# A change to a kernel

A Trainium2 kernel in raw Bass for eight cores. Each change is traced through the code before it is run; then its result is given, and at the end why.

## The inputs

From the reference program:

~~~python
kernel_name = 'mk_sandwich_d1_jaxref_1024_717a54'
~~~

The reference program's inputs, by name, type and shape, before any split over the cores:

~~~text
L0_attn_x: float32 [8, 4096, 1024]
L0_attn_norm1_w: float32 [1024]
L0_attn_norm1_b: float32 [1024]
L0_attn_gate_w: float32 [1024, 2048]
L0_attn_gate_b: float32 [2048]
L0_attn_state_w: float32 [1024, 1024]
L0_attn_state_b: float32 [1024]
L0_attn_out_w: float32 [1024, 1024]
L0_attn_out_b: float32 [1024]
L0_attn_norm2_w: float32 [1024]
L0_attn_norm2_b: float32 [1024]
L0_attn_mlp_w1: float32 [1024, 4096]
L0_attn_mlp_b1: float32 [4096]
L0_attn_mlp_w2: float32 [4096, 1024]
L0_attn_mlp_b2: float32 [1024]
L0_ffn_router_w: float32 [1024, 8]
L0_ffn_router_b: float32 [8]
L0_ffn_sw1: float32 [1024, 2048]
L0_ffn_sb1: float32 [2048]
L0_ffn_sw2: float32 [2048, 1024]
L0_ffn_sb2: float32 [1024]
L0_ffn_rw1: float32 [8, 1024, 2048]
L0_ffn_rb1: float32 [8, 2048]
L0_ffn_rw2: float32 [8, 2048, 1024]
L0_ffn_rb2: float32 [8, 1024]
~~~

## The kernel

This version passes the check below. Parts that the changes do not touch are left out, as marked.

~~~python
import numpy as np
from contextlib import ExitStack
import concourse.bass as bass
import concourse.mybir as mybir
from concourse.bass_utils import run_bass_kernel_spmd
F32 = mybir.dt.float32
BF16 = mybir.dt.bfloat16
I32 = mybir.dt.int32
AF = mybir.ActivationFunctionType
ALU = mybir.AluOpType
AX = mybir.AxisListType
D = 1024
DC = 8
TT = 512
TC = 4
HM = 4096
HF = 2048
# ... lines 18 to 41 stand in the diff
    dx = nc.dram_tensor("x", [S, D], F32, kind="ExternalInput")
    dy = nc.dram_tensor("y", [S, D], F32, kind="ExternalOutput")
# ... lines 44 to 57 left out
    d_id = nc.dram_tensor("ident_f32", [128, 128], F32, kind="ExternalInput")
    d_bconst = nc.dram_tensor("bconst", [128, 512], BF16, kind="ExternalInput")
    d_slot0 = nc.dram_tensor("slot0", [NSL, 2], I32, kind="ExternalInput")
# ... lines 61 to 67 stand in the diff
    ec1 = [nc.dram_tensor(f"ec1{h}", [NE * 128, 8192], BF16, kind="Internal") for h in "ab"]
    ec2 = [nc.dram_tensor(f"ec2{h}", [NE * 128, 8192], BF16, kind="Internal") for h in "ab"]
    sc1 = nc.dram_tensor("sc1", [128, 8 * HF], BF16, kind="Internal")
    sc2 = nc.dram_tensor("sc2", [128, 16 * D], BF16, kind="Internal")
    yd = nc.dram_tensor("yd", [NT, 128, 4096], BF16, kind="Internal")
    x1d = nc.dram_tensor("x1d", [S, D], F32, kind="Internal")
# ... lines 74 to 78 left out
    sb = lambda n, s, d=F32: ctx.enter_context(nc.sbuf_tensor(n, s, d))
    ident = sb("ident", [128, 128])
    bconst = sb("bconst_s", [128, 512], BF16)
    identb, tri, ones128 = bconst[:, 0:128], bconst[:, 128:256], bconst[:, 256:384]
    ones_b = bconst[0:1, 256:384]
    iotas = sb("iotas_s", [128, 64])
    IO_E, IO_E4, IO_P, IO_J = 0, 8, 16, 20
    rowsb = sb("rowsb", [1, 2048 + 16], BF16)
    rb2all = sb("rb2all", [NE + 1, 1024], BF16)
    w2kT = sb("w2kT", [NE + 1, S], BF16)
    routw = sb("routw", [128, 64], BF16)
    colsb = sb("colsb", [128, 128])
    CB_STATE, CB_GATE, CB_MLP1, CB_SB1 = 0, 8, 24, 56
# ... lines 92 to 95 left out
    hcol = sb("hcol", [128, 16])
    stx = sb("stx", [128, 48])
# ... lines 98 to 103 stand in the diff
    r01 = sb("r01", [128, 8])
    rr = sb("rr", [128, 4])
# ... lines 106 to 113 left out
    tmp = sb("tmp", [128, 32])
    w2k = sb("w2k", [128, 32])
    mb = sb("mb", [128, 32], BF16)
    runb = sb("runb", [128, 8])
# ... lines 118 to 134 left out
    at = lambda n, off, s, d=F32: nc.alloc_sbuf_tensor_at(n, s, d, offset=A0 + off * K)
    GW = at("GW", 0, [128, 16384], BF16)
    STW = at("STW", 32, [128, 8192], BF16)
    X0 = [at("X0a", 48, [128, 4096]), at("X0b", 64, [128, 4096])]
    Ftn = at("Ftn", 80, [128, 4096])
# ... lines 140 to 144 left out
    DR = [at(f"DR{i}", 144 + 2 * i, [128, 512]) for i in range(2)]
    Bys = [at(f"Bys{i}", 152 + 8 * i, [128, 4096], BF16) for i in range(2)]
# ... lines 147 to 160 stand in the diff
           [at("EW1ba", 48, [128, 8192], BF16), at("EW1bb", 64, [128, 8192], BF16)]]
    EW2 = [[at("EW2aa", 32, [128, 8192], BF16), at("EW2ab", 112, [128, 8192], BF16)],
# ... lines 163 to 165 left out
    RB = [at(f"RB{i}", 148 + i, [128, 16]) for i in range(2)]
    HE = [at(f"HE{i}", 152 + 8 * i, [128, 16 * GT], BF16) for i in range(2)]
# ... lines 168 to 170 left out
    HS = [at("HS0", 32, [128, 8192], BF16), at("HS1", 112, [128, 8192], BF16)]
    AC = [at(f"AC{i}", 80 + 4 * i, [128, D]) for i in range(4)]
# ... lines 173 to 186 stand in the diff
        c_pt0 c_pt1 c_pt2 c_xg0 c_xg1 c_w10a c_w10b c_w11a c_w11b c_w20a c_w20b c_w21a c_w21b
        c_f1a c_f1b c_f2a c_f2b
# ... lines 189 to 191 left out
    sm = {n: ctx.enter_context(nc.semaphore(n)) for n in names}
# ... lines 193 to 197 left out
    rows_t = lambda d, t: d.ap()[t * TT:(t + 1) * TT, :].rearrange("(tc p) f -> p tc f", p=128)
    fold = lambda buf: buf[:, :].rearrange("p (tc f) -> p tc f", f=D)
    chunk = lambda d, c: d.ap()[c * 128:(c + 1) * 128, :]
    on = lambda ap: bass.IndirectOffsetOnAxis(ap=ap, axis=0)
# ... lines 202 to 213 stand in the diff
    convs = [(ec[h].ap()[e * 128:(e + 1) * 128, :].rearrange("p (c n) -> p c n", n=1024),
              kcn(dw["rw1"].ap()[e], 0, h * 1024, 1024) if ec is ec1 else kcn(dw["rw2"].ap()[e], h * 1024, 0, 1024))
             for e in range(NE) for ec in (ec1, ec2) for h in range(2)]
# ... lines 217 to 221 left out
    def sync_program(q):
        q.dma_start(ident[:, :], d_id.ap()).then_inc(sm["c_id"], 16)
        q.dma_start(fold(X0[0]), rows_t(dx, 0)).then_inc(c_x[0], 16)
# ... lines 225 to 231 left out
        q.dma_start(Bys[0][:, 0:2 * D].bitcast(F32), dw["state_b"].ap()).then_inc(sm["c_sb"], 16)
        q.dma_start(sld.ap(), d_slot0.ap()).then_inc(sm["c_sl0"], 16)
        for t in range(NT):
            if t + 2 < NT:
                q.wait_ge(sm["v_tn"], t + 1)
                q.dma_start(fold(X0[t % 2]), rows_t(dx, t + 2)).then_inc(c_x[t % 2], 16)
            else:
                q.wait_ge(sm["v_tn"], t + 1)
                q.dma_start(fold(M[t % 2]), rows_t(dx, t % 2)).then_inc(sm[f"c_m{t % 2}"], 16)
            if t >= 1:
                q.wait_ge(sm["v_scan"], 8 * t)
# ... lines 243 to 303 stand in the diff
                q.wait_ge(sm["p_sh"], 16 * (t - 1))
            q.dma_start(XL[t % 2][:, :], xtd.ap()[t]).then_inc(sm[f"c_xl{t % 2}"], 16)
# ... lines 306 to 343 left out
    def gpsimd_program(g):
        def cast(i):
            dst, source = convs[i]
            g.dma_start(dst, source).then_inc(sm[f"c_cv{i // 4}"], 16)
# ... lines 348 to 365 left out
        for t in range(NT - 1):
            g.wait_ge(sm["p_state"], 16 * t + 1)
            if t < 2:
                for i in range(9 * t, 9 * t + 9):
                    src, k0, n0 = man[i]
                    g.dma_start(wcache.ap()[i].rearrange("p (c n) -> p c n", n=512),
                                kcn(dw[src].ap(), k0, n0, 512)).then_inc(sm["c_rc"], 16)
# ... lines 373 to 377 left out
        def scatter_ids(t):
            g.wait_ge(sm["v_idx"], t + 1)
            for n in range(TC * t, TC * t + TC):
                for i in range(2):
# ... lines 382 to 395 stand in the diff
        bound = g.to_reg(NE * 128 - 1)
        g.wait_ge(sm["c_sca"], 16 * 8 * NT)
# ... lines 398 to 417 left out
        def load_first(j, h):
# ... lines 419 to 425 stand in the diff
        def load_second(j, h):
            if j < 2:
                g.wait_ge(sm["v_tn4"], NT)
                g.wait_ge(sm["c_x1"], 16 * NT)
# ... lines 430 to 475 left out
    def tensor_program(pe):
        def piece(kind, t, i):
            g = RIDX[(kind, t, i)]
            pe.wait_ge(sm[f"c_r{g % NR}"], 16 * (g // NR + 1))
            return RS[g % NR]
# ... lines 481 to 515 left out
        def state(t, fo):
# ... lines 517 to 521 left out
            for which in range(2):
# ... lines 523 to 528 left out
                for kc in range(DC):
                    c0 = kc * 1024 + fo * 128
                    ins = pe.matmul(BK(4 + (2 * fo + which) % 4), STW[:, c0:c0 + 128],
# ... lines 532 to 605 stand in the diff
            pe.wait_ge(sm["v_fin"], 4 * (t + 1))
            for tc in range(TC):
                for kc in range(DC):
                    pe.matmul(BK(3)[:, tc * 8:tc * 8 + 8], xT[:, kc * 512 + tc * 128: kc * 512 + (tc + 1) * 128],
                              routw[:, kc * 8:(kc + 1) * 8], start=(kc == 0), stop=False)
                ins = pe.matmul(BK(3)[:, tc * 8:tc * 8 + 8], ones_b, rowsb[0:1, 2048:2048 + 8],
# ... lines 612 to 632 stand in the diff
        for fc in range(DC):
            tr1(0, fc)
        for t in range(NT):
# ... lines 636 to 642 left out
            for fo in range(8):
# ... lines 644 to 646 left out
                    tr1(t + 1, 5 + 2 * fo)
# ... lines 648 to 675 stand in the diff
        weights_t(NT - 1)
        tensor_experts(pe)
        tensor_shared(pe)
    def tensor_experts(pe):
        def transposed(j):
# ... lines 681 to 684 left out
            for q in range(2):
                if j >= 1:
                    pe.wait_ge(sm["a_he"], 16 * (j - 1) + 13 + q)
                for kk in range(4):
                    for h in range(2):
                        ins = pe.transpose(BKB(q)[:, kk * GT + h * 128:kk * GT + (h + 1) * 128],
# ... lines 691 to 734 left out
    def tensor_shared(pe):
# ... lines 736 to 749 left out
        for t in range(NT):
# ... lines 751 to 753 left out
            for tc in range(TC):
                for fh in range(2):
                    n = 8 * t + 2 * tc + fh
                    bk = 4 + n % 4
# ... lines 758 to 762 left out
                    pe.matmul(BK(bk), w2kT[:, t * TT + tc * 128:t * TT + (tc + 1) * 128],
                              rb2all[:, fh * 512:(fh + 1) * 512], start=False, stop=True).then_inc(sm["p_sw2"], 1)
    def scalar_program(s):
        def xnf(t, fc):
            s.wait_ge(sm["p_tr1"], 8 * t + fc + 1)
            s.activation(XNF[:, fc * 512:(fc + 1) * 512], BK(fc % 4), AF.Identity,
                         scale=colsb[:, CB_N1W + fc:CB_N1W + fc + 1],
                         bias=colsb[:, CB_N1B + fc:CB_N1B + fc + 1]).then_inc(sm["a_xnf"], 1)
# ... lines 771 to 785 stand in the diff
            xnf(0, fc)
        for t in range(NT):
            for fo in range(8):
                s.wait_ge(sm["p_gate"], 16 * t + fo + 1)
                s.activation(BK(fo % 4), BK(fo % 4), AF.Silu,
                             bias=colsb[:, CB_GATE + fo:CB_GATE + fo + 1]).then_inc(sm["a_silu"], 1)
            for fo in range(8):
                s.wait_ge(sm["p_gate"], 16 * t + 8 + fo + 1)
                s.activation(Bgg[:, fo * 512:(fo + 1) * 512], BK(fo % 4), AF.Silu,
                             bias=colsb[:, CB_GATE + 8 + fo:CB_GATE + 8 + fo + 1]).then_inc(sm["a_gg"], 1)
# ... lines 796 to 798 left out
            else:
                s.wait_ge(sm["v_scan"], 8 * t)
            s.activation(dtmp[:, :], BK(7), AF.Exp, bias=bbar[:, 0:1])
            s.drain()
            s.activation(drep[:, :], dtmp[:, :], AF.Ln, bias=1.0).then_inc(sm["a_ds"], 1)
            s.drain()
            s.activation(darep[:, :], drep[:, :], AF.Exp, scale=-1.0).then_inc(sm["a_da"], 1)
            if t + 1 < NT:
                s.wait_ge(sm["v_xg"], 8 * (t + 1))
# ... lines 808 to 828 stand in the diff
            if j >= 2:
                s.wait_ge(sm["p_e2"], 4 * (j - 1))
            for hc in range(16):
                s.wait_ge(sm["p_e1"], 16 * j + hc + 1)
                s.activation(HE[par][:, hc * GT:(hc + 1) * GT], BK(hc % 4)[:, 0:GT], AF.Gelu,
                             bias=RB[par][:, hc:hc + 1]).then_inc(sm["a_he"], 1)
        for t in range(NT):
            for hc in range(16):
                s.wait_ge(sm["p_sh"], 16 * t + hc + 1)
# ... lines 838 to 843 left out
    def vector_program(v):
        def newton(dst, var, n):
            v.tensor_scalar(nv[:, 0:n], var, EPS, None, ALU.add)
            v.drain()
            v.tensor_scalar(ni[:, 0:n], nv[:, 0:n].bitcast(I32), 1, None, ALU.logical_shift_right)
            v.drain()
            v.tensor_scalar(dst.bitcast(I32), ni[:, 0:n], -1.0, 1597463007.0, ALU.mult, ALU.add)
            v.drain()
            for _ in range(3):
                v.scalar_tensor_tensor(nt_[:, 0:n], dst, -0.5, dst, ALU.mult, ALU.mult)
                v.drain()
                v.tensor_tensor(nt_[:, 0:n], nt_[:, 0:n], nv[:, 0:n], ALU.mult)
                v.drain()
                v.scalar_tensor_tensor(dst, nt_[:, 0:n], 1.5, dst, ALU.add, ALU.mult)
                v.drain()
        def stats(src, st, mv):
            for tc in range(TC):
                for h in range(2):
                    v.bn_stats(st[:, tc * 12 + 6 * h: tc * 12 + 6 * h + 6],
                               src[:, tc * 1024 + 512 * h: tc * 1024 + 512 * (h + 1)])
            v.drain()
            aggregate(st, mv)
        def aggregate(st, mv):
            for tc in range(TC):
                v.bn_aggr(mv[:, tc * 2:tc * 2 + 2], st[:, tc * 12:tc * 12 + 12])
            v.drain()
        def normed(dst, src, mean, scale):
            for tc in range(TC):
                ins = v.tensor_scalar(dst[:, tc * 1024:(tc + 1) * 1024], src[:, tc * 1024:(tc + 1) * 1024],
                                      mean[tc], scale[tc], ALU.subtract, ALU.mult)
            return ins
        cols4 = lambda buf, c0, step=1: [buf[:, c0 + step * tc:c0 + step * tc + 1] for tc in range(TC)]
# ... lines 876 to 900 left out
        def normed0(t):
            if t >= 1:
                v.wait_ge(sm["p_tr1"], 8 * t)
            normed(Ftn, X0[t % 2], cols4(mean0, TC * t), cols4(r01, 4 * (t % 2))).then_inc(sm["v_tn"], 1)
        def to_bf16(t, fc):
# ... lines 906 to 966 stand in the diff
        v.memset(rb2all[:, :], 0.0)
# ... lines 968 to 972 left out
        for fc in range(DC):
            to_bf16(0, fc)
        for t in range(NT):
# ... lines 976 to 997 left out
            if t + 2 < NT:
# ... lines 999 to 1004 stand in the diff
                    if t >= 2:
# ... lines 1006 to 1011 stand in the diff
                                       ALU.add, ALU.mult).then_inc(sm["v_u"], 1)
                v.wait_ge(sm["p_state"], 16 * t + 2 * fo + 2)
                v.drain()
                v.scalar_tensor_tensor(DR[fo % 2][:, :], BK(4 + (2 * fo + 1) % 4), bias, UR[fo % 2][:, :],
                                       ALU.add, ALU.mult).then_inc(sm["v_dbu"], 1)
# ... lines 1017 to 1022 left out
                v.tensor_tensor_scan(Bys[par][:, fo * 512:(fo + 1) * 512], darep[:, :], DR[fo % 2][:, :], init,
                                     ALU.mult, ALU.add).then_inc(sm["v_scan"], 1)
            v.drain()
# ... lines 1026 to 1048 stand in the diff
        vector_tables(v)
        vector_experts(v)
        vector_shared(v, newton)
    def vector_routing(v):
        g3 = lambda buf: buf[:, 0:32].rearrange("p (c e) -> p c e", e=NE)
        per_c = lambda buf, c0: buf[:, c0:c0 + TC].unsqueeze(2).to_broadcast([128, TC, NE])
        per_e = lambda buf, c0: buf[:, c0:c0 + NE].unsqueeze(1).to_broadcast([128, TC, NE])
# ... lines 1056 to 1066 left out
        def logits_max(t):
            lg = BK(3)[:, 0:32].rearrange("p (c e) -> p c e", e=NE)
            v.wait_ge(sm["p_rt"], t + 1)
            v.reduce_max(smr[:, 0:4], lg, axis=AX.X)
            v.drain()
            v.tensor_tensor(g3(px), lg, per_c(smr, 0), ALU.subtract).then_inc(sm["v_sub"], 1)
        def routed(t):
            w1c = wts[:, TC * t:TC * t + TC]
            w2c = wts[:, NCH + TC * t:NCH + TC * t + TC]
            v.wait_ge(sm["a_exp"], t + 1)
            v.reduce_sum(smr[:, 4:8], g3(px), axis=AX.X)
            v.drain()
            v.reciprocal(smr[:, 8:12], smr[:, 4:8])
            v.drain()
            v.tensor_tensor(g3(px), g3(px), per_c(smr, 8), ALU.mult)
            v.drain()
            first_of_max(px, w1c, tmp, oh1)
            v.scalar_tensor_tensor(px[:, :], oh1[:, :], -2.0, px[:, :], ALU.mult, ALU.add)
            v.drain()
            first_of_max(px, w2c, tmp, oh2)
            v.tensor_tensor(mb[:, :], oh1[:, :], oh2[:, :], ALU.add).then_inc(sm["v_mb"], 1)
            if t >= 1:
                v.wait_ge(sm["p_wt"], t)
            v.tensor_tensor(g3(w2k), g3(oh1), w1c.unsqueeze(2).to_broadcast([128, TC, NE]), ALU.mult)
            v.tensor_tensor(g3(tmp), g3(oh2), w2c.unsqueeze(2).to_broadcast([128, TC, NE]), ALU.mult)
# ... lines 1092 to 1102 stand in the diff
            v.reduce_sum(smr[:, 16:20], g3(oh1), axis=AX.X)
            v.reduce_sum(smr[:, 20:24], g3(oh2), axis=AX.X)
            v.drain()
            v.tensor_copy(ridx[:, TC * t:TC * t + TC], smr[:, 16:20])
            v.tensor_copy(ridx[:, NCH + TC * t:NCH + TC * t + TC], smr[:, 20:24]).then_inc(sm["v_idx"], 1)
# ... lines 1108 to 1252 left out
def kernel(**inputs):
    S = inputs["L0_attn_x"].shape[1]
# ... lines 1255 to 1260 left out
~~~

## The check

Each version is built for the chip and then run in the instruction-level simulator with its race detector on. The run must end, and the outputs must be finite and agree with the reference within bounds. A version can fail by a data race, a semaphore race, a deadlock, NaN or inf, wrong values, a read of memory that it has not written, or a refusal by the build. The simulator fills memory that was never written with NaN and refuses most reads of bytes that still belong to an earlier tile.

## Change 1, to the kernel above

~~~diff
--- before.py
+++ after.py
@@ -18,24 +18,28 @@
 NE = 8
 EPS = 1e-5
 GT = 256
-NR = 5
+NR = 4
 FAR = 1 << 20
 def _ring_pieces():
     man = [("out_w", 0, nh * 512) for nh in range(2)]
     man += [("mlp_w1", 0, q * 512) for q in range(8)]
     man += [("mlp_w2", kq * 1024, fh * 512) for fh in range(2) for kq in range(4)]
     return man
-def _ring_order(NT):
+def _ring_order(NP):
     order = [("out", 0, nh) for nh in range(2)]
-    for t in range(NT):
-        order += [("mlp1", t, q) for q in range(8)]
-        if t + 1 < NT:
-            order += [("out", t + 1, nh) for nh in range(2)]
-        order += [("mlp2", t, i) for i in range(8)]
+    for p in range(NP):
+        order += [("mlp1", p, q) for q in range(4)]
+        order += [("mlp2", p, i) for i in (0, 1, 4, 5)]
+        order += [("mlp1", p, q) for q in (4, 5)]
+        if p + 1 < NP:
+            order += [("out", p + 1, nh) for nh in range(2)]
+        order += [("mlp1", p, q) for q in (6, 7)]
+        order += [("mlp2", p, i) for i in (2, 3, 6, 7)]
     return order
 def build(S):
     NT = S // TT
     NCH = S // 128
+    NP = NT // 2
     NG = (2 * S) // GT + NE - 1
     NSL = NE * S + NG * GT
     nc = bass.Bass("TRN2", target_bir_lowering=False)
@@ -61,7 +65,7 @@
     d_pairs = nc.dram_tensor("pairs", [128, 4 * NCH], I32, kind="ExternalInput")
     d_iota = nc.dram_tensor("iotas", [128, 64], F32, kind="ExternalInput")
     man = _ring_pieces()
-    ring = _ring_order(NT)
+    ring = _ring_order(NP)
     RIDX = {k: g for g, k in enumerate(ring)}
     NPIECE = len(man)
     wcache = nc.dram_tensor("wcache", [NPIECE, 128, 4096], BF16, kind="Internal")
@@ -98,6 +102,11 @@
     sta = sb("sta", [128, 48])
     mvx = sb("mvx", [128, 8])
     mva = sb("mva", [128, 8])
+    stb = sb("stb", [128, 48])
+    sty = sb("sty", [128, 48])
+    stz = sb("stz", [128, 48])
+    mvb = sb("mvb", [128, 8])
+    rn = [sb(f"rn{i}", [128, 4]) for i in range(2)]
     mean0 = sb("mean0", [128, NCH])
     r0 = sb("r0", [128, NCH])
     r1 = sb("r1", [128, 4])
@@ -147,14 +156,16 @@
     drep = at("drep", 168, [128, 512])
     darep = at("darep", 170, [128, 512])
     dtmp = at("dtmp", 172, [128, 512])
-    RS = [at(f"RS{i}", 8 * i if i < 4 else 112, [128, 4096], BF16) for i in range(NR)]
+    RS = [at(f"RS{i}", 8 * i, [128, 4096], BF16) for i in range(NR)]
     H1 = [at("H1a", 32, [128, 8192], BF16), at("H1b", 136, [128, 8192], BF16)]
-    M = [at("M0", 48, [128, 4096]), at("M1", 64, [128, 4096])]
-    XB = at("XB", 96, [128, 4096])
-    x2T = at("x2T", 120, [128, 4096], BF16)
+    M = [at(f"M{i}", o, [128, 4096]) for i, o in enumerate((48, 64, 96, 152))]
+    Ftn2 = at("Ftn2", 80, [128, 4096])
+    XB = [at("XB", 80, [128, 4096]), at("XBz", 48, [128, 4096])]
+    x2T = [at("x2Ta", 112, [128, 4096], BF16), at("x2Tb", 120, [128, 4096], BF16)]
     xT = at("xT", 128, [128, 4096], BF16)
-    ysL = [at(f"ysL{i}", 152 + 8 * i, [128, 4096], BF16) for i in range(2)]
     tn4 = at("tn4", 168, [128, 4096], BF16)
+    ys0 = [at("ys0a", 152, [128, 4096], BF16), at("ys0b", 112, [128, 4096], BF16)]
+    ysn = [at("ysna", 128, [128, 4096], BF16), at("ysnb", 168, [128, 4096], BF16)]
     t3 = at("t3", 152, [128, NG * 8])
     t4 = at("t4", 154, [128, NG * 8])
     EW1 = [[at("EW1aa", 0, [128, 8192], BF16), at("EW1ab", 16, [128, 8192], BF16)],
@@ -173,14 +184,16 @@
     XR = [at(f"XR{i}", 96 + 4 * i, [128, D]) for i in range(3)]
     GA = [at(f"GA{i}", o, [128, D]) for i, o in enumerate((108, 128, 132, 136, 140, 144, 168, 172))]
     XL = [at("XL0", 160, [128, 4096], BF16), at("XL1", 152, [128, 4096], BF16)]
-    h1 = lambda c, o0, o1: H1[c // 16][:, (c % 16) * 512 + o0:(c % 16) * 512 + o1]
+    h1 = lambda side, c, o0, o1: H1[side][:, (c % 16) * 512 + o0:(c % 16) * 512 + o1]
+    xb = lambda t: XB[1] if t == NT - 1 else XB[0]
+    ysl = lambda t: ys0[t] if t < 2 else ysn[t % 2]
     psum = ctx.enter_context(nc.psum_tensor("pall", [128, 4096], F32))
     BK = lambda i: psum[:, 512 * i:512 * (i + 1)]
     BKB = lambda i: psum[:, 512 * i:512 * (i + 1)].bitcast(BF16)
     names = """c_id c_col c_qb c_qgb c_sl0 c_g0 c_g1 c_g2 c_g3 c_s0 c_s1 c_x0 c_x1l c_ys0 c_ys1
-        c_rc c_r0 c_r1 c_r2 c_r3 c_r4 c_m0 c_m1 c_xb c_yl0 c_yl1 c_x1 c_xn c_xt c_sca c_sb
+        c_rc c_r0 c_r1 c_r2 c_r3 c_m0 c_m1 c_m2 c_m3 c_xb c_xbz c_yl0 c_yl1 c_x1 c_xn c_xt c_sca c_sb
         c_cv0 c_cv1 c_cv2 c_cv3 c_cv4 c_cv5 c_cv6 c_cv7 c_cv8
-        p_tr1 p_gate p_delta p_state p_out p_tr2 p_h1 p_m2k p_mlp p_tr3 p_rt p_rank p_wt
+        p_tr1 p_gate p_delta p_state p_out p_tr2 p_h1 p_mlp p_tr3 p_rt p_rank p_wt
         a_xnf a_silu a_gg a_ds a_da a_x2 a_h1 a_exp a_wt
         v_bbar v_wbar v_tn v_xnb v_xg v_u v_dbu v_scan v_mid v_tn2 v_bout v_x1 v_tn4 v_fin
         v_sub v_mb v_w2k v_idx v_one v_tab0 v_tab
@@ -202,12 +215,12 @@
     kcn = lambda d, r0_, c0, n: d[r0_:r0_ + 1024, c0:c0 + n].rearrange("(c p) n -> p c n", p=128)
     PNO = {"out": 0, "mlp1": 2, "mlp2": 10}
     def piece_used(g):
-        kind, t, i = ring[g]
+        kind, p, i = ring[g]
         if kind == "out":
-            return sm["p_out"], 8 * t + 4 * i + 4
+            return sm["p_out"], 16 * p + 8 + 4 * i + 4
         if kind == "mlp1":
-            return sm["p_h1"], 32 * t + 4 * i + 4
-        return sm["p_m2k"], 8 * t + i + 1
+            return sm["p_h1"], 64 * p + 8 * i + 8
+        return sm["p_mlp"], 32 * p + 16 * (i % 4 // 2) + 8 + 4 * (i // 4) + 4
     cols = [(CB_STATE, "state_b_c", 8), (CB_GATE, "gate_b_c", 16), (CB_MLP1, "mlp_b1_c", 32), (CB_SB1, "sb1_c", 16),
             (CB_N1W, "n1w_c", 8), (CB_N1B, "n1b_c", 8), (CB_N2W, "n2w_c", 8), (CB_N2B, "n2b_c", 8)]
     NQB, NCOL, NQGB = 16 * 3, 16 * len(cols), 16 * 6
@@ -243,61 +256,81 @@
                 q.dma_start(yd.ap()[t - 1], Bys[(t - 1) % 2][:, :]).then_inc(sm[f"c_ys{(t - 1) % 2}"], 16)
         q.wait_ge(sm["c_ys0"], 16 * (NT // 2))
         q.wait_ge(sm["v_xg"], 8 * (NT - 1) + 1)
-        q.dma_start(ysL[0][:, :], yd.ap()[0]).then_inc(sm["c_yl0"], 16)
+        q.dma_start(ysl(0)[:, :], yd.ap()[0]).then_inc(sm["c_yl0"], 16)
         q.wait_ge(sm["c_rc"], 16 * NPIECE)
-        for g, (kind, t, i) in enumerate(ring):
+        for g, (kind, p, i) in enumerate(ring):
             if g == 0:
                 q.wait_ge(sm["p_gate"], 16 * NT)
-            elif g == NR - 1:
-                q.wait_ge(sm["p_delta"], NT)
             if g >= NR:
                 q.wait_ge(*piece_used(g - NR))
             q.dma_start(RS[g % NR][:, :], wcache.ap()[PNO[kind] + i]).then_inc(sm[f"c_r{g % NR}"], 16)
-            if g == NR - 1:
-                q.wait_ge(sm["v_xg"], 8 * NT)
-                q.dma_start(fold(XB), rows_t(dx, 0)).then_inc(sm["c_xb"], 16)
-            elif g == NR + 1:
-                q.wait_ge(sm["v_scan"], 8 * NT)
-                q.dma_start(yd.ap()[NT - 1], Bys[1][:, :]).then_inc(sm["c_ys1"], 16)
-                q.wait_ge(sm["c_ys1"], 16 * (NT // 2))
-                q.dma_start(ysL[1][:, :], yd.ap()[1]).then_inc(sm["c_yl1"], 16)
+            if g == 1:
+                q.wait_ge(sm["p_delta"], NT)
+                q.wait_ge(sm["c_ys1"], 16)
+                q.dma_start(ysl(1)[:, :], yd.ap()[1]).then_inc(sm["c_yl1"], 16)
             if g >= NR:
                 moves(q, *ring[g - NR])
         sync_last(q)
-    def moves(q, kind, t, i):
-        if kind == "out" and i == 1 and t >= 1 and t + 1 < NT:
-            q.wait_ge(sm["p_out"], 8 * t + 8)
-            q.dma_start(ysL[(t + 1) % 2][:, :], yd.ap()[t + 1]).then_inc(sm[f"c_yl{(t + 1) % 2}"], 16)
-        if kind == "mlp1" and t >= 1 and i == 2:
-            leave_x1(q, t - 1)
-        if kind == "mlp1" and t >= 1 and i == 4:
-            leave_norm(q, t - 1)
-        if kind == "mlp1" and t >= 1 and i == 7:
-            leave_xt(q, t - 1)
+    def moves(q, kind, p, i):
+        a, b = 2 * p, 2 * p + 1
+        if kind == "mlp1" and i == 0 and p == 0:
+            q.wait_ge(sm["v_scan"], 8 * NT)
+            q.dma_start(yd.ap()[NT - 1], Bys[1][:, :]).then_inc(sm["c_ys1"], 16)
+            q.wait_ge(sm["v_xg"], 8 * NT)
+            q.dma_start(fold(M[2]), rows_t(dx, 2)).then_inc(sm["c_m2"], 16)
+            q.wait_ge(sm["c_ys1"], 16 * (NT // 2))
+            q.wait_ge(sm["p_out"], 8)
+            q.dma_start(fold(M[3]), rows_t(dx, 3)).then_inc(sm["c_m3"], 16)
+        if kind == "mlp1" and i == 0 and p >= 1:
+            leave_x1(q, a - 2)
+        if kind == "mlp1" and i == 1 and p >= 1:
+            leave_norm(q, a - 2)
+        if kind == "mlp1" and i == 3:
+            if p >= 1:
+                leave_xt(q, a - 2)
+                leave_x1(q, b - 2)
+                leave_norm(q, b - 2)
+                leave_xt(q, b - 2)
+            if p + 1 < NP:
+                if p >= 1:
+                    q.wait_ge(sm["c_xn"], 16 * a)
+                    q.wait_ge(sm["p_tr3"], 4 * a)
+                q.dma_start(ysl(b + 2)[:, :], yd.ap()[b + 2]).then_inc(sm["c_yl1"], 16)
+                if p >= 1:
+                    q.wait_ge(sm["c_xt"], 16 * a)
+                    q.wait_ge(sm["p_rt"], a)
+                q.dma_start(ysl(a + 2)[:, :], yd.ap()[a + 2]).then_inc(sm["c_yl0"], 16)
+        if kind == "mlp1" and i == 7:
+            if p + 1 < NP:
+                q.wait_ge(sm["p_tr2"], 8 * (b + 3))
+            q.dma_start(fold(xb(a)), rows_t(dx, a)).then_inc(sm["c_xb"], 16)
+            if p + 1 == NP:
+                q.dma_start(fold(xb(b)), rows_t(dx, b)).then_inc(sm["c_xbz"], 16)
     def leave_x1(q, t):
         q.wait_ge(sm["v_x1"], t + 1)
-        q.dma_start(rows_t(x1d, t), fold(XB)).then_inc(sm["c_x1"], 16)
-        if t + 2 < NT:
-            q.dma_start(fold(M[t % 2]), rows_t(dx, t + 2)).then_inc(sm[f"c_m{t % 2}"], 16)
+        q.dma_start(rows_t(x1d, t), fold(xb(t))).then_inc(sm["c_x1"], 16)
+        if t + 4 < NT:
+            q.dma_start(fold(M[t % 4]), rows_t(dx, t + 4)).then_inc(sm[f"c_m{t % 4}"], 16)
     def leave_norm(q, t):
         q.wait_ge(sm["v_tn4"], t + 1)
         q.dma_start(rows_t(xnd, t), fold(tn4)).then_inc(sm["c_xn"], 16)
-        if t + 1 < NT:
+        if t % 2 == 0 and t + 2 < NT:
             q.wait_ge(sm["c_x1"], 16 * (t + 1))
-            q.dma_start(fold(XB), rows_t(dx, t + 1)).then_inc(sm["c_xb"], 16)
+            q.dma_start(fold(xb(t + 1)), rows_t(dx, t + 1)).then_inc(sm["c_xb"], 16)
     def leave_xt(q, t):
         q.wait_ge(sm["v_fin"], 4 * (t + 1))
         q.dma_start(xtd.ap()[t], xT[:, :]).then_inc(sm["c_xt"], 16)
     def sync_last(q):
         q.wait_ge(sm["c_cv0"], 64)
-        q.wait_ge(sm["p_mlp"], 8 * NT)
+        q.wait_ge(sm["p_mlp"], 32 * NP)
         for h in range(2):
             q.dma_start(EW1[0][h][:, :], ec1[h].ap()[0:128, :]).then_inc(c_f1[h], 16)
         for h in range(2):
             q.dma_start(EW2[0][h][:, :], ec2[h].ap()[0:128, :]).then_inc(c_f2[h], 16)
-        leave_x1(q, NT - 1)
-        leave_norm(q, NT - 1)
-        leave_xt(q, NT - 1)
+        for t in (NT - 2, NT - 1):
+            leave_x1(q, t)
+            leave_norm(q, t)
+            leave_xt(q, t)
         q.wait_ge(sm["c_xt"], 16 * NT)
         def load_tile(t):
             if t >= 2:
@@ -382,14 +415,18 @@
                     k = i * NCH + n
                     g.indirect_dma_start(out=sld.ap(), out_offset=on(ridx[:, k:k + 1]),
                                          in_=pairs[:, 2 * k:2 * k + 2], in_offset=None).then_inc(sm["c_sca"], 16)
-        for t in range(NT):
-            g.wait_ge(sm["p_h1"], 32 * t + 16)
-            cast(15 + 2 * t)
-            cast(16 + 2 * t)
-            if t == 0:
-                cast(31)
-            if t >= 1:
-                scatter_ids(t - 1)
+        for p in range(NP):
+            for k in range(4):
+                g.wait_ge(sm["p_h1"], 64 * p + 16 * k + 8)
+                if 4 * p + k < 15:
+                    cast(15 + 4 * p + k)
+                if p == 0 and k in (1, 3):
+                    cast(30 + k // 2)
+                if p >= 1 and k == 2:
+                    scatter_ids(2 * p - 2)
+            if p >= 1:
+                scatter_ids(2 * p - 1)
+        scatter_ids(NT - 2)
         scatter_ids(NT - 1)
         gpsimd_experts(g, cast)
     def gpsimd_experts(g, cast):
@@ -419,7 +456,8 @@
             if j >= 2:
                 g.wait_ge(sm["p_e1"], 16 * (j - 2) + 8 * (h + 1))
             else:
-                g.wait_ge(sm["v_x1"], NT)
+                g.wait_ge(sm["v_tn4"], NT)
+                g.wait_ge(sm["c_x1"], 16 * NT)
             g.indirect_dma_start(out=EW1[j % 2][h][:, :], out_offset=None, in_=ec1[h].ap(),
                                  in_offset=on(widx[:, j:j + 1]),
                                  bounds_check=bound, oob_is_err=False).then_inc(c_w1[j % 2][h], 16)
@@ -532,74 +570,91 @@
                                     (Bgg if which else Bxg)[:, kc * 512:(kc + 1) * 512],
                                     start=(kc == 0), stop=(kc == DC - 1))
                 ins.then_inc(sm["p_state"], 1)
-        def out(t):
-            pe.wait_ge(sm[f"c_yl{t % 2}"], 16 * (t // 2 + 1))
+        def out(p, side):
+            t = 2 * p + side
+            pe.wait_ge(sm[f"c_yl{side}"], 16 * (p + 1))
             for nh in range(2):
-                ws = piece("out", t, nh)
+                ws = piece("out", p, nh)
                 for tc in range(TC):
                     n = 4 * nh + tc
                     if n >= 2:
                         pe.wait_ge(sm["v_mid"], 8 * t + n - 2 + 1)
                     elif t == 0:
                         pe.wait_ge(sm["a_gg"], 8 * NT)
-                    elif n == 0:
-                        pe.wait_ge(sm["a_x2"], 8 * t)
-                        if t >= 3:
-                            pe.wait_ge(sm["a_wt"], t - 2)
-                    elif t >= 2:
-                        pe.wait_ge(sm["v_sub"], t - 1)
+                    elif side == 1:
+                        pe.wait_ge(sm["v_mid"], 8 * t - 1 + n)
+                    elif p >= 2:
+                        pe.wait_ge(sm["v_fin"], 4 * t - 8)
                     for kc in range(DC):
-                        pe.matmul(BK(2 + n % 2), ysL[t % 2][:, kc * 512 + tc * 128: kc * 512 + (tc + 1) * 128],
+                        pe.matmul(BK(2 + n % 2), ysl(t)[:, kc * 512 + tc * 128: kc * 512 + (tc + 1) * 128],
                                   ws[:, kc * 512:(kc + 1) * 512], start=(kc == 0), stop=False)
                     pe.matmul(BK(2 + n % 2), ones_b, rowsb[0:1, nh * 512:(nh + 1) * 512],
                               start=False, stop=True).then_inc(sm["p_out"], 1)
         def tr2(t):
             pe.wait_ge(sm["v_tn2"], t + 1)
+            pe.wait_ge(sm["v_mid"], 8 * (t + 2 - t % 2))
+            if t >= 2:
+                pe.wait_ge(sm["a_h1"], 32 * (t - t % 2))
             if t >= 1:
-                pe.wait_ge(sm["a_h1"], 32 * t)
+                pe.wait_ge(sm["a_x2"], 8 * t)
             for fc in range(DC):
                 if fc >= 3:
                     pe.wait_ge(sm["a_x2"], 8 * t + fc - 3 + 1)
                 for tcj in range(TC):
                     ins = pe.transpose(BK(fc % 3)[:, tcj * 128:(tcj + 1) * 128],
-                                       Ftn[:, tcj * 1024 + fc * 128: tcj * 1024 + (fc + 1) * 128], ident[:, :])
+                                       Ftn2[:, tcj * 1024 + fc * 128: tcj * 1024 + (fc + 1) * 128], ident[:, :])
                 ins.then_inc(sm["p_tr2"], 1)
-        def mlp1(t, q):
-            ws = piece("mlp1", t, q)
+        def mlp1(p, q):
+            ws = piece("mlp1", p, q)
             if q == 0:
-                pe.wait_ge(sm["a_x2"], 8 * (t + 1))
-            for fl in range(4):
-                hc = 4 * q + fl
-                if hc >= 2:
-                    pe.wait_ge(sm["a_h1"], 32 * t + hc - 2 + 1)
-                for kc in range(DC):
-                    ins = pe.matmul(BK(hc % 2), ws[:, kc * 512 + fl * 128:kc * 512 + (fl + 1) * 128],
-                                    x2T[:, kc * 512:(kc + 1) * 512], start=(kc == 0), stop=(kc == DC - 1))
-                ins.then_inc(sm["p_h1"], 1)
-        def mlp2(t, fh):
-            if fh == 0:
-                pe.wait_ge(sm["a_h1"], 32 * (t + 1))
-                if t >= 1:
-                    pe.wait_ge(sm["v_fin"], 4 * t)
-            for kq in range(4):
-                ws = piece("mlp2", t, 4 * fh + kq)
-                for tc in range(TC):
-                    if fh == 1 and kq == 0:
-                        pe.wait_ge(sm["v_bout"], 8 * t + tc + 1)
-                    for k in range(8):
-                        ins = pe.matmul(BK(4 + tc), h1(8 * kq + k, tc * 128, (tc + 1) * 128),
-                                        ws[:, k * 512:(k + 1) * 512], start=(kq == 0 and k == 0), stop=False)
-                ins.then_inc(sm["p_m2k"], 1)
+                pe.wait_ge(sm["a_x2"], 16 * (p + 1))
+            if q == 4 and p >= 1:
+                pe.wait_ge(sm["a_wt"], 2 * p - 1)
+            for side in range(2):
+                for fl in range(4):
+                    n = 64 * p + 8 * q + 4 * side + fl
+                    if n >= 2:
+                        pe.wait_ge(sm["a_h1"], n - 1)
+                    for kc in range(DC):
+                        ins = pe.matmul(BK(n % 2), ws[:, kc * 512 + fl * 128:kc * 512 + (fl + 1) * 128],
+                                        x2T[side][:, kc * 512:(kc + 1) * 512], start=(kc == 0), stop=(kc == DC - 1))
+                    ins.then_inc(sm["p_h1"], 1)
+        def mlp2(p, hh, side, fh):
+            bank = 0 if p == NP - 1 and hh == 1 and side == 1 and fh == 1 else 4
+            ws = [piece("mlp2", p, 4 * fh + 2 * hh + k) for k in range(2)]
+            pe.wait_ge(sm["a_h1"], 64 * p + 32 * hh + 28 + 4 * side)
             for tc in range(TC):
-                pe.matmul(BK(4 + tc), ones_b, rowsb[0:1, 1024 + fh * 512:1024 + (fh + 1) * 512],
-                          start=False, stop=True).then_inc(sm["p_mlp"], 1)
+                n = 32 * p + 16 * hh + 8 * side + 4 * fh + tc
+                if bank == 4 and n >= 4:
+                    pe.wait_ge(sm["v_bout"], n - 3)
+                if bank == 4 and n % 16 == 0 and p >= 1:
+                    pe.wait_ge(sm["v_fin"], 4 * (2 * p - 1))
+                if bank == 4 and n % 32 == 16 and p >= 1:
+                    pe.wait_ge(sm["a_wt"], 2 * p)
+                    pe.wait_ge(sm["v_idx"], 2 * p)
+                for k in range(16):
+                    last = hh == 0 and k == 15
+                    ins = pe.matmul(BK(bank + tc), h1(side, k, tc * 128, (tc + 1) * 128),
+                                    ws[k // 8][:, (k % 8) * 512:(k % 8 + 1) * 512], start=(k == 0), stop=last)
+                if hh == 1:
+                    ins = pe.matmul(BK(bank + tc), ones_b, rowsb[0:1, 1024 + fh * 512:1024 + (fh + 1) * 512],
+                                    start=False, stop=True)
+                ins.then_inc(sm["p_mlp"], 1)
         def tr3(t):
+            bank = 4 * (1 - t % 2)
             pe.wait_ge(sm["v_tn4"], t + 1)
+            pe.wait_ge(sm["v_bout"], 16 * (t + 1 + (1 - t % 2)))
+            if t % 2:
+                pe.wait_ge(sm["v_sub"], t)
+                pe.wait_ge(sm["a_h1"], min(32 * (t + 2), 32 * NT))
+            if t == NT - 1:
+                pe.wait_ge(sm["v_idx"], t)
+                pe.wait_ge(sm["a_wt"], t)
             for i in range(4):
                 for fc in (2 * i, 2 * i + 1):
                     for tcj in range(TC):
                         o = (fc % 2) * 512 + tcj * 128
-                        ins = pe.transpose(BKB(4 + i)[:, o:o + 128],
+                        ins = pe.transpose(BKB(bank + i)[:, o:o + 128],
                                            tn4[:, tcj * 1024 + fc * 128: tcj * 1024 + (fc + 1) * 128], identb)
                 ins.then_inc(sm["p_tr3"], 1)
         def router(t):
@@ -612,21 +667,22 @@
                                 start=False, stop=True)
             ins.then_inc(sm["p_rt"], 1)
         def rank(t):
+            bk = 4 if t % 2 else 2
             pe.wait_ge(sm["v_mb"], t + 1)
+            if t % 2:
+                pe.wait_ge(sm["v_bout"], min(16 * (t + 2), 32 * NP))
             for c in range(TC):
                 for b in range(c):
-                    pe.matmul(BK(3)[:, c * 8:c * 8 + 8], ones128, mb[:, b * 8:b * 8 + 8], start=(b == 0), stop=False)
-                pe.matmul(BK(3)[:, c * 8:c * 8 + 8], tri, mb[:, c * 8:c * 8 + 8], start=(c == 0), stop=True)
+                    pe.matmul(BK(bk)[:, c * 8:c * 8 + 8], ones128, mb[:, b * 8:b * 8 + 8], start=(b == 0), stop=False)
+                pe.matmul(BK(bk)[:, c * 8:c * 8 + 8], tri, mb[:, c * 8:c * 8 + 8], start=(c == 0), stop=True)
             for c in range(TC):
-                ins = pe.matmul(BK(3)[:, 32:40], ones128, mb[:, c * 8:c * 8 + 8], start=(c == 0), stop=(c == TC - 1))
+                ins = pe.matmul(BK(bk)[:, 32:40], ones128, mb[:, c * 8:c * 8 + 8], start=(c == 0), stop=(c == TC - 1))
             ins.then_inc(sm["p_rank"], 1)
         def weights_t(t):
+            bk = 5 if t % 2 else 1
             pe.wait_ge(sm["v_w2k"], t + 1)
-            pe.wait_ge(sm["a_x2"], 8 * min(t + 3, NT))
-            if t >= 1:
-                pe.wait_ge(sm["a_wt"], t)
             for tc in range(TC):
-                ins = pe.transpose(BK(2)[0:8, tc * 128:(tc + 1) * 128], w2k[:, tc * 8:tc * 8 + 8], ident[:, :])
+                ins = pe.transpose(BK(bk)[0:8, tc * 128:(tc + 1) * 128], w2k[:, tc * 8:tc * 8 + 8], ident[:, :])
             ins.then_inc(sm["p_wt"], 1)
         pe.wait_ge(sm["c_id"], 16)
         pe.wait_ge(sm["v_tn"], 1)
@@ -648,28 +704,53 @@
                 if not more and fo == 3:
                     pe.wait_ge(sm["c_qb"], NQB)
                     pe.wait_ge(sm["c_qgb"], NQGB)
-                    out(0)
+                    out(0, 0)
+                    out(0, 1)
         tr2(0)
-        for t in range(NT):
-            for q in range(5):
-                mlp1(t, q)
-            if t >= 1:
-                tr3(t - 1)
-            mlp1(t, 5)
-            mlp1(t, 6)
-            if t >= 1:
-                router(t - 1)
-            mlp1(t, 7)
-            if t + 1 < NT:
-                out(t + 1)
-            mlp2(t, 0)
-            if t >= 1:
-                rank(t - 1)
-            if t + 1 < NT:
-                tr2(t + 1)
-            mlp2(t, 1)
-            if t >= 1:
-                weights_t(t - 1)
+        tr2(1)
+        for p in range(NP):
+            pa, pb, na, nb = 2 * p - 2, 2 * p - 1, 2 * p + 2, 2 * p + 3
+            mlp1(p, 0)
+            mlp1(p, 1)
+            if p >= 1:
+                tr3(pa)
+            mlp1(p, 2)
+            if p >= 1:
+                router(pa)
+            mlp1(p, 3)
+            mlp2(p, 0, 0, 0)
+            if p >= 1:
+                tr3(pb)
+            mlp2(p, 0, 0, 1)
+            if p >= 1:
+                router(pb)
+            mlp2(p, 0, 1, 0)
+            if p >= 1:
+                rank(pa)
+                weights_t(pa)
+            mlp2(p, 0, 1, 1)
+            mlp1(p, 4)
+            mlp1(p, 5)
+            if p >= 1:
+                rank(pb)
+                weights_t(pb)
+            if p + 1 < NP:
+                out(p + 1, 0)
+                out(p + 1, 1)
+            mlp1(p, 6)
+            mlp1(p, 7)
+            mlp2(p, 1, 0, 0)
+            if p + 1 < NP:
+                tr2(na)
+            mlp2(p, 1, 0, 1)
+            if p + 1 < NP:
+                tr2(nb)
+            mlp2(p, 1, 1, 0)
+            mlp2(p, 1, 1, 1)
+        tr3(NT - 2)
+        router(NT - 2)
+        rank(NT - 2)
+        weights_t(NT - 2)
         tr3(NT - 1)
         router(NT - 1)
         rank(NT - 1)
@@ -771,15 +852,26 @@
         def to_x2(t):
             for fc in range(DC):
                 s.wait_ge(sm["p_tr2"], 8 * t + fc + 1)
-                s.activation(x2T[:, fc * 512:(fc + 1) * 512], BK(fc % 3), AF.Identity,
+                s.activation(x2T[t % 2][:, fc * 512:(fc + 1) * 512], BK(fc % 3), AF.Identity,
                              scale=colsb[:, CB_N2W + fc:CB_N2W + fc + 1],
                              bias=colsb[:, CB_N2B + fc:CB_N2B + fc + 1]).then_inc(sm["a_x2"], 1)
+        def gelus(p, q):
+            for side in range(2):
+                for fl in range(4):
+                    n = 64 * p + 8 * q + 4 * side + fl
+                    hc = 4 * q + fl
+                    if n == 4:
+                        s.wait_ge(sm["v_scan"], 8 * NT)
+                    s.wait_ge(sm["p_h1"], n + 1)
+                    s.activation(h1(side, hc, 0, 512), BK(n % 2), AF.Gelu,
+                                 bias=colsb[:, CB_MLP1 + hc:CB_MLP1 + hc + 1]).then_inc(sm["a_h1"], 1)
         def exp_logits(t):
             s.wait_ge(sm["v_sub"], t + 1)
             s.activation(px[:, :], px[:, :], AF.Exp).then_inc(sm["a_exp"], 1)
         def keep_weights(t):
             s.wait_ge(sm["p_wt"], t + 1)
-            s.activation(w2kT[0:8, t * TT:(t + 1) * TT], BK(2)[0:8, :], AF.Identity).then_inc(sm["a_wt"], 1)
+            s.activation(w2kT[0:8, t * TT:(t + 1) * TT], BK(5 if t % 2 else 1)[0:8, :],
+                         AF.Identity).then_inc(sm["a_wt"], 1)
         s.wait_ge(sm["c_col"], NCOL)
         s.wait_ge(sm["v_one"], 1)
         for fc in range(DC):
@@ -808,21 +900,26 @@
                 for fc in range(DC):
                     xnf(t + 1, fc)
         to_x2(0)
-        for t in range(NT):
-            for hc in range(32):
-                if t == 0 and hc == 16:
-                    s.wait_ge(sm["v_scan"], 8 * NT)
-                s.wait_ge(sm["p_h1"], 32 * t + hc + 1)
-                s.activation(h1(hc, 0, 512), BK(hc % 2), AF.Gelu,
-                             bias=colsb[:, CB_MLP1 + hc:CB_MLP1 + hc + 1]).then_inc(sm["a_h1"], 1)
-            if t >= 1:
-                exp_logits(t - 1)
-            if t + 1 < NT:
-                to_x2(t + 1)
-            if t >= 1:
-                keep_weights(t - 1)
-        exp_logits(NT - 1)
-        keep_weights(NT - 1)
+        to_x2(1)
+        for p in range(NP):
+            for q in range(4):
+                gelus(p, q)
+            if p >= 1:
+                exp_logits(2 * p - 2)
+                exp_logits(2 * p - 1)
+                keep_weights(2 * p - 2)
+            for q in range(4, 6):
+                gelus(p, q)
+            if p >= 1:
+                keep_weights(2 * p - 1)
+            for q in range(6, 8):
+                gelus(p, q)
+            if p + 1 < NP:
+                to_x2(2 * p + 2)
+                to_x2(2 * p + 3)
+        for t in (NT - 2, NT - 1):
+            exp_logits(t)
+            keep_weights(t)
         for j in range(NG):
             par = j % 2
             s.wait_ge(sm[f"c_rb{par}"], 16 * (j // 2 + 1))
@@ -906,61 +1003,72 @@
             v.wait_ge(sm["a_xnf"], 8 * t + fc + 1)
             v.tensor_copy(Bxn[:, fc * 512:(fc + 1) * 512], XNF[:, fc * 512:(fc + 1) * 512]).then_inc(sm["v_xnb"], 1)
         def residual(t):
-            v.wait_ge(sm[f"c_m{t % 2}"], 16 * (t // 2 + 1))
-            normed(M[t % 2], M[t % 2], cols4(mean0, TC * t), cols4(r0, TC * t))
+            v.wait_ge(sm[f"c_m{t % 4}"], 16 * (t // 4 + 1))
+            normed(M[t % 4], M[t % 4], cols4(mean0, TC * t), cols4(r0, TC * t))
             v.drain()
         def after_out(t):
-            m = M[t % 2]
+            m, st, mv = M[t % 4], (sta, stb)[t % 2], (mva, mvb)[t % 2]
             for n in range(8):
                 nh, tc = n // 4, n % 4
                 o = tc * 1024 + nh * 512
                 v.wait_ge(sm["p_out"], 8 * t + n + 1)
                 v.tensor_tensor(m[:, o:o + 512], BK(2 + n % 2), m[:, o:o + 512], ALU.add).then_inc(sm["v_mid"], 1)
                 v.drain()
-                v.bn_stats(sta[:, tc * 12 + 6 * nh:tc * 12 + 6 * nh + 6], m[:, o:o + 512])
-            v.drain()
-            aggregate(sta, mva)
-            newton(rr[:, :], mva[:, 1:8:2], 4)
+                v.bn_stats(st[:, tc * 12 + 6 * nh:tc * 12 + 6 * nh + 6], m[:, o:o + 512])
+            v.drain()
+            aggregate(st, mv)
+            newton(rn[t % 2][:, :], mv[:, 1:8:2], 4)
+        def normed2(t):
             if t >= 1:
                 v.wait_ge(sm["p_tr2"], 8 * t)
             else:
                 v.wait_ge(sm["p_tr1"], 8 * NT)
-            normed(Ftn, m, cols4(mva, 0, 2), cols4(rr, 0)).then_inc(sm["v_tn2"], 1)
-        def after_mlp(t, fh):
-            m = M[t % 2]
+            if t % 2 == 0 and t >= 2:
+                v.wait_ge(sm["c_x1"], 16 * (t - 2))
+            normed(Ftn2, M[t % 4], cols4((mva, mvb)[t % 2], 0, 2), cols4(rn[t % 2], 0)).then_inc(sm["v_tn2"], 1)
+        def after_mlp(p, hh, side, fh):
+            t = 2 * p + side
+            m, st = M[t % 4], (stx, sty)[side]
+            bank = 0 if p == NP - 1 and hh == 1 and side == 1 and fh == 1 else 4
             for tc in range(TC):
                 o = tc * 1024 + fh * 512
-                v.wait_ge(sm["p_mlp"], 8 * t + 4 * fh + tc + 1)
-                v.tensor_tensor(m[:, o:o + 512], BK(4 + tc), m[:, o:o + 512], ALU.add).then_inc(sm["v_bout"], 1)
-            v.drain()
-            for tc in range(TC):
-                o = tc * 1024 + fh * 512
-                v.bn_stats(stx[:, tc * 12 + 6 * fh:tc * 12 + 6 * fh + 6], m[:, o:o + 512])
-            v.drain()
+                v.wait_ge(sm["p_mlp"], 32 * p + 16 * hh + 8 * side + 4 * fh + tc + 1)
+                v.tensor_tensor(m[:, o:o + 512], BK(bank + tc), m[:, o:o + 512], ALU.add).then_inc(sm["v_bout"], 1)
+            v.drain()
+            if hh == 1:
+                for tc in range(TC):
+                    o = tc * 1024 + fh * 512
+                    v.bn_stats(st[:, tc * 12 + 6 * fh:tc * 12 + 6 * fh + 6], m[:, o:o + 512])
+                v.drain()
         def leave(t):
-            m = M[t % 2]
-            aggregate(stx, mvx)
+            m, x1 = M[t % 4], xb(t)
+            aggregate((stx, sty)[t % 2], mvx)
             newton(rr[:, :], mvx[:, 1:8:2], 4)
             normed(m, m, cols4(mvx, 0, 2), cols4(rr, 0))
             v.drain()
-            v.wait_ge(sm["c_xb"], 16 * (t + 1))
+            if t == NT - 1:
+                v.wait_ge(sm["c_xbz"], 16)
+            else:
+                v.wait_ge(sm["c_xb"], 16 * (t + 1))
             for tc in range(TC):
-                ins = v.tensor_tensor(XB[:, tc * 1024:(tc + 1) * 1024], XB[:, tc * 1024:(tc + 1) * 1024],
+                ins = v.tensor_tensor(x1[:, tc * 1024:(tc + 1) * 1024], x1[:, tc * 1024:(tc + 1) * 1024],
                                       m[:, tc * 1024:(tc + 1) * 1024], ALU.add)
             ins.then_inc(sm["v_x1"], 1)
             v.drain()
-            stats(XB, sta, mva)
-            newton(rr[:, :], mva[:, 1:8:2], 4)
+            stats(x1, stz, mvx)
+            newton(rr[:, :], mvx[:, 1:8:2], 4)
             if t >= 1:
                 v.wait_ge(sm["c_xn"], 16 * t)
                 v.wait_ge(sm["p_tr3"], 4 * t)
-            normed(tn4, XB, cols4(mva, 0, 2), cols4(rr, 0)).then_inc(sm["v_tn4"], 1)
+            normed(tn4, x1, cols4(mvx, 0, 2), cols4(rr, 0)).then_inc(sm["v_tn4"], 1)
+        def to_xt(t):
             if t >= 1:
                 v.wait_ge(sm["c_xt"], 16 * t)
                 v.wait_ge(sm["p_rt"], t)
+            bank = 4 * (1 - t % 2)
             for i in range(4):
                 v.wait_ge(sm["p_tr3"], 4 * t + i + 1)
-                v.tensor_copy(xT[:, i * 1024:(i + 1) * 1024], BKB(4 + i)).then_inc(sm["v_fin"], 1)
+                v.tensor_copy(xT[:, i * 1024:(i + 1) * 1024], BKB(bank + i)).then_inc(sm["v_fin"], 1)
             v.drain()
         logits_max, routed, ranked = vector_routing(v)
         v.memset(w2kT[:, :], 1.0)
@@ -999,6 +1107,7 @@
                 stats0(t + 2)
             if t == NT - 1:
                 residual(0)
+                residual(1)
             for fo in range(8):
                 if fo == 0:
                     v.wait_ge(sm["a_ds"], t + 1)
@@ -1006,6 +1115,8 @@
                         v.wait_ge(sm[f"c_ys{par}"], 16 * (t // 2))
                 if fo == 4 and t == NT - 1:
                     after_out(0)
+                    normed2(0)
+                    after_out(1)
                 bias = colsb[:, CB_STATE + fo:CB_STATE + fo + 1]
                 v.wait_ge(sm["p_state"], 16 * t + 2 * fo + 1)
                 v.scalar_tensor_tensor(UR[fo % 2][:, :], BK(4 + (2 * fo) % 4), bias, drep[:, :],
@@ -1026,23 +1137,51 @@
             if t + 1 < NT:
                 v.tensor_copy(hcol[:, par * 8:par * 8 + 8], Bys[par][:, 511:4096:512])
                 v.drain()
-        for t in range(NT):
-            if t >= 1:
-                after_mlp(t - 1, 1)
-                leave(t - 1)
-            if t + 1 < NT:
-                residual(t + 1)
-            if t >= 1:
-                logits_max(t - 1)
-            if t + 1 < NT:
-                after_out(t + 1)
-            if t >= 1:
-                routed(t - 1)
-            after_mlp(t, 0)
-            if t >= 1:
-                ranked(t - 1)
-        after_mlp(NT - 1, 1)
+        normed2(1)
+        for p in range(NP):
+            a, b, pa, pb = 2 * p, 2 * p + 1, 2 * p - 2, 2 * p - 1
+            if p >= 1:
+                to_xt(pa)
+                leave(pb)
+                logits_max(pa)
+            after_mlp(p, 0, 0, 0)
+            if p >= 1:
+                routed(pa)
+                to_xt(pb)
+            after_mlp(p, 0, 0, 1)
+            if p >= 1:
+                logits_max(pb)
+            after_mlp(p, 0, 1, 0)
+            if p >= 1:
+                ranked(pa)
+                routed(pb)
+            after_mlp(p, 0, 1, 1)
+            if p + 1 < NP:
+                residual(a + 2)
+                residual(b + 2)
+            if p >= 1:
+                ranked(pb)
+            if p + 1 < NP:
+                after_out(a + 2)
+                normed2(a + 2)
+                after_out(b + 2)
+            after_mlp(p, 1, 0, 0)
+            if p + 1 < NP:
+                normed2(b + 2)
+            after_mlp(p, 1, 0, 1)
+            if p + 1 < NP:
+                after_mlp(p, 1, 1, 0)
+                leave(a)
+            else:
+                leave(a)
+                after_mlp(p, 1, 1, 0)
+            after_mlp(p, 1, 1, 1)
+        to_xt(NT - 2)
         leave(NT - 1)
+        logits_max(NT - 2)
+        routed(NT - 2)
+        ranked(NT - 2)
+        to_xt(NT - 1)
         logits_max(NT - 1)
         routed(NT - 1)
         ranked(NT - 1)
@@ -1092,11 +1231,12 @@
             v.drain()
             v.tensor_tensor(w2k[:, :], w2k[:, :], tmp[:, :], ALU.add).then_inc(sm["v_w2k"], 1)
         def ranked(t):
+            bk = BK(4 if t % 2 else 2)
             v.wait_ge(sm["p_rank"], t + 1)
             v.drain()
-            v.tensor_tensor(g3(tmp), BK(3)[:, 0:32].rearrange("p (c e) -> p c e", e=NE), per_e(runb, 0), ALU.add)
-            v.drain()
-            v.tensor_tensor(runb[:, :], BK(3)[:, 32:40], runb[:, :], ALU.add)
+            v.tensor_tensor(g3(tmp), bk[:, 0:32].rearrange("p (c e) -> p c e", e=NE), per_e(runb, 0), ALU.add)
+            v.drain()
+            v.tensor_tensor(runb[:, :], bk[:, 32:40], runb[:, :], ALU.add)
             v.tensor_tensor(oh1[:, :], oh1[:, :], tmp[:, :], ALU.mult)
             v.tensor_tensor(oh2[:, :], oh2[:, :], tmp[:, :], ALU.mult)
             v.drain()
~~~

### Trace

1. Hunks in order.
- NR 5 to 4, and `_ring_order(NP)` now walks pairs of tiles: mlp1 0-3, mlp2 (0,1,4,5), mlp1 4-5, next out, mlp1 6-7, mlp2 (2,3,6,7).
- New statistics tiles stb, sty, stz, mvb, rn.
- Map in KiB: RS 0-32, M at 48/64/96/152, Ftn2 and XB[0] at 80, XBz at 48, x2T at 112/120, xT and ysna at 128, ys0a at 152, ys0b at 112, tn4 and ysnb at 168.
- Semaphores: c_r4 and p_m2k removed; c_m2, c_m3 and c_xbz added.
- Sync: `piece_used`, the ring loop, `moves`, the leave functions and `sync_last`.
- GpSimd: casts and scatters per pair; `load_first` gains waits.
- PE: out, tr2, mlp1, mlp2, tr3, rank and weights_t with new banks and order.
- Scalar: gelus by side, and a new order for exp and keep_weights.
- Vector: after_out and normed2 split, leave and to_xt split, a new main loop, and new banks in ranked.

2. Constants. The old casts 15+2t and 16+2t, with cast(31) apart, cover entries 15 to 31 of convs for NT=8, so NP=4. The new code does 15..29 by `4 * p + k < 15`, plus 30 and 31 at p=0, k=1 and 3. Each is issued once. Small tiles grow by under 1 KiB; A0 is left out, so no total can be formed.

3. Ring. For hh=0, `4 * fh + 2 * hh + k` gives 0,1 and 4,5; hh=1 gives 2,3 and 6,7, matching the order. Four consecutive pieces occupy four slots. piece_used for mlp2 i=5, p=0 is 0+8+4+4=16, the last increment of side 1, fh 1, hh 0. For out i=1, p=1 it is 16+8+4+4=32, equal to four tiles of 8. For mlp1 it is 64p+8i+8. All three agree with the PE loops.

4. Does H1 get overwritten while mlp2 reads it? gelus(p,4) waits for p_h1 from mlp1(p,4), issued on PE after all of mlp2(p,0,..). The Trainium skill's TensorE page says matmuls start and complete in program order, so the half is free. Side 1's first write, n=4, waits `v_scan >= 8 * NT`, as old hc 16 did.

5. PSUM, middle trip p=1, pa=0, pb=1.
- tr3(0) uses banks 4-7 and waits v_bout 32. mlp2 n=32 then waits v_fin 4.
- tr3(1) uses 0-3 and waits v_sub 1 and a_h1 96, so gelus q 0-3 have left banks 0 and 1.
- rank(0) in bank 2 follows router(1), which waits v_fin 8.
- weights_t(0) in bank 1 follows the a_h1 96 wait in mlp2 side 1; mlp1 q=4 waits a_wt 1.
- rank(1) in bank 4 waits v_bout 48; mlp2 n=48 waits a_wt 2 and v_idx 2.
- out(2,0) in bank 2 follows ranked(0): rank(1) waited v_mb 2, and routed(1) comes after ranked(0) on Vector.

6. The last trip moves the final mlp2 to banks 0-3. a_h1 256 frees banks 0 and 1, and the v_idx 6 and a_wt 6 waits at n=112 free the routing uses. tr3(7) waits v_bout 128, v_sub 7, v_idx 7 and a_wt 7. These close.

7. Can the sync queue deadlock at ("mlp1",1,3)? It has already loaded mlp2 0,1,4,5. It waits for v_fin 8, v_x1 2, p_tr3 8 and p_rt 2. PE reaches tr3(1) after mlp2(1,0,0,0), and router(1) after mlp2(1,0,0,1), with no piece beyond those four. Vector's leave(1) needs c_xn 16 and c_xb 32; both come from leave_norm(0) at ("mlp1",1,1). No cycle. Scalar's order, with keep_weights(0) ahead of gelus(1,4), matches PE.

8. Shared tn4/ysnb and xT/ysna: the p=1 load of ysl(5) waits c_xn 32 and p_tr3 8; that of ysl(4) waits c_xt 32 and p_rt 2. leave(2) and to_xt(2) overwrite them only after after_out(5) and after_out(4). ys0b shares 112 with x2Ta, but tr2(0) is behind out(0,1) on PE. M[3] over ys0a and Bys1 waits c_ys1 64 and p_out 8. All closed by explicit completion waits.

9. XB[0] carries x1 of tiles 0..6 and shares bytes with Ftn2. Stores out of it are `q.dma_start(rows_t(x1d, t), fold(xb(t))).then_inc(sm["c_x1"], 16)`. What orders the next write behind each store?
- Even t to t+1: leave_norm waits `c_x1 >= 16 * (t + 1)` before loading. Closed.
- Odd t to the next normed2: normed2(a+2) waits `c_x1 >= 16 * (t - 2)`. For t=4 that is 32, covering tiles 0 and 1. Closed.
- Next xb(a) load for p=1: `p_tr2 >= 8 * (b + 3)` = 48 needs tr2(5), behind normed2(4) and its c_x1 32. Closed through that chain.

10. The same load at p=3, a=6: `if p + 1 < NP` skips the p_tr2 wait, then `q.dma_start(fold(xb(a)), rows_t(dx, a))` writes XB[0]. The previous user is x1 of tile 5, stored by leave_x1(b - 2) at ("mlp1",3,3). c_x1 at 96 would show that store complete. Candidates:
- leave_norm(4) waits c_x1 80, before that store is issued.
- leave_norm(5) has odd t, so it skips its c_x1 wait.
- normed2(6), in p=2, waited only 64, and there is no normed2 in p=3.
- The ("mlp1",3,3) branch with c_xn and c_xt waits is skipped.
- piece_used waits p_h1 256, which does not depend on c_x1 96.
- load_first and load_second wait c_x1 128, afterwards and on another queue.

No printed line waits for `c_x1` 96 between the two.

11. Could queue order stand in? Both transfers are on sync with the same 128-partition SBUF view. The Trainium skill's DMA page says the ordering an author has is the completion semaphore and that the same queue is not a substitute; it does grant that once a later descriptor of one engine completes, an earlier one has finished reading. That softens the hazard on silicon, since this is a write after a read, but nothing orders DMAs across engines and the program holds no `c_x1` 96 wait before the load. In simulated time the store has very likely ended, so values stay right. A detector that works from semaphores still sees an unordered read and write of 80-96.

12. Remaining places. XBz over M0: tile 4's M0 was last read in leave(4), covered by v_x1 5. EW1 slot 1 over XBz and M1 now waits v_tn4 8 and c_x1 128. sync_last waits p_mlp 128 before overwriting RS and H1a. Counts c_m0..3 reach 32 each, as `t // 4 + 1` expects. These close.

13. Ranking: the only open fault is step 10, the tile-5 x1 store from XB[0] against the tile-6 residual load into it, present on every schedule as a missing order. Deadlock, bank and value suspicions closed. The forecast is a data race report, with doubt left for a detector that takes same-queue DMAs as ordered.

Verdict before the run: it fails with a data race (chance of passing: 33 in 100).

### Result

The version passed the check.

## Why change 1 passed

A near version failed with a data race:

~~~text
PsumBankConflict: PSUM bank conflict (core 0): PE WRITE(pall) and the earlier DVE READ(pall) both use PSUM bank 2, partitions 0-31, and nothing orders them: the earlier instruction is DVE instruction #847 and engine PE is only synchronized with DVE instructions through #845.
Prior Instruction I-24209 : DVE TensorTensor out=[dt.float32@M3_70_set+2560:[[4096, 128], [1, 512]]] in=[dt.float32@pall_set+1024:[[4096, 128], [1, 512]], dt.float32@M3_70_set+2560:[[4096, 128], [1, 512]]] op=AluOpType.add  update:S[v_mid]++1
[cut]
~~~

From that version to this one:

~~~diff
--- before.py
+++ after.py
@@ -593,4 +593,5 @@
         def tr2(t):
             pe.wait_ge(sm["v_tn2"], t + 1)
+            pe.wait_ge(sm["v_mid"], 8 * (t + 2 - t % 2))
             if t >= 2:
                 pe.wait_ge(sm["a_h1"], 32 * (t - t % 2))
@@ -608,4 +609,6 @@
             if q == 0:
                 pe.wait_ge(sm["a_x2"], 16 * (p + 1))
+            if q == 4 and p >= 1:
+                pe.wait_ge(sm["a_wt"], 2 * p - 1)
             for side in range(2):
                 for fl in range(4):
@@ -629,4 +632,5 @@
                 if bank == 4 and n % 32 == 16 and p >= 1:
                     pe.wait_ge(sm["a_wt"], 2 * p)
+                    pe.wait_ge(sm["v_idx"], 2 * p)
                 for k in range(16):
                     last = hh == 0 and k == 15
@@ -643,4 +647,8 @@
             if t % 2:
                 pe.wait_ge(sm["v_sub"], t)
+                pe.wait_ge(sm["a_h1"], min(32 * (t + 2), 32 * NT))
+            if t == NT - 1:
+                pe.wait_ge(sm["v_idx"], t)
+                pe.wait_ge(sm["a_wt"], t)
             for i in range(4):
                 for fc in (2 * i, 2 * i + 1):
@@ -662,4 +670,6 @@
             bk = 4 if t % 2 else 2
             pe.wait_ge(sm["v_mb"], t + 1)
+            if t % 2:
+                pe.wait_ge(sm["v_bout"], min(16 * (t + 2), 32 * NP))
             for c in range(TC):
                 for b in range(c):
~~~

The easiest place to break is PSUM bank 2 at `tr2(na)`. In pair p=0, `out(1, 1)` leaves tile 3's results in banks 2 and 3. Vector runs `normed2(a + 2)` before `after_out(b + 2)`, so `v_tn2` 3 says nothing about tile 3. `tr2(2)` then transposes fc=2 into `BK(fc % 3)`, bank 2. The line that keeps this right is `pe.wait_ge(sm["v_mid"], 8 * (t + 2 - t % 2))`: for t=2 it waits for 32, all eight adds of tiles 0 to 3.

The near version lacks it. Its message names a DVE add on M3 at offset 2560 = 2*1024 + 512, so tc=2, nh=1, n=6, reading PSUM from 1024, bank 2. PE's last wait there is `out` n=7, `v_mid` 8*3+6 = 30, which covers only n=5. That fits #845 against #847. The PE instruction is cut, but on PE the next write to bank 2 after `out` n=7 is in `tr2(na)`, so it is `tr2(2)` or, by the same arithmetic for tile 7, `tr2(6)`.

The deciding rule comes from the message: two engines may share a bank only if something orders them. The PSUM page agrees, per bank and 32-partition quadrant. The wait closes no cycle here: `out(1, 1)`, which feeds those adds, precedes `tr2(2)` on PE, and the run ended.

The trace in hindsight. Steps 10 and 11 went wrong. They found no `c_x1` 96 wait between tile 5's store from `XB[0]` and `dma_start(fold(xb(a)), rows_t(dx, a))`; that reading of the semaphores holds. The assumption was that the detector reports a later write behind an earlier read when both are DMAs on the sync queue. The run did not report it, and does not show why. Step 11 had itself quoted the point against it: on one queue of one engine, a completed later descriptor means the earlier one has finished reading, and both transfers split 128 partitions the same way. That should have lowered the weight of the finding. The page gives no general order between DMAs, so the chip is not settled by this pass.

Step 5 checked the banks of tr3, rank, weights_t and out but no step visited `tr2` against `after_out`. Comparing `BK(fc % 3)` with `BK(2 + n % 2)` would have shown the riskiest bank and its wait.

To carry over. When a change moves a producer ahead of another tile's consumer on one engine, list each PSUM bank the next PE write touches and check that its wait counts the last reader of that bank, not only the readiness of its own input. Here a missing `c_x1` 96 wait between a read and a later write on one DMA queue drew no report, while such a bank conflict did in the near version.
